# A change to a kernel

A Trainium2 kernel in raw Bass. Each change is traced through the code before it is run; then its result is given, and at the end why.

## The kernel

This version passes the check below. Parts that the changes do not touch are left out, as marked.

~~~python
from contextlib import ExitStack
import concourse.bass as bass
from concourse import mybir
F32 = mybir.dt.float32
BF16 = mybir.dt.bfloat16
U32 = mybir.dt.uint32
ACT = mybir.ActivationFunctionType
ALU = mybir.AluOpType
AX_X = mybir.AxisListType.X
P = 128
HALF = 512
EPS = 1e-5
LIMIT = 7.0
ALPHA = 1.702
STEP_CAP = 30.0
def decoder_layer(nc, t, out):
    B, S, D = t["x"].shape
    DI = t["W_dt"].shape[0]
    N = t["A_log"].shape[1]
    KTAPS = t["conv_w"].shape[1]
    PAD = KTAPS - 1
    E = t["gate_wT"].shape[1]
    I = t["mlp2_wT"].shape[1]
    LK = t["ctxT"].shape[1] // B
    DK, CT, TT = D // P, DI // P, S // P
    NH = S // HALF
    TH = TT // NH
    KEYS = LK // 2
    ALLK = B * LK
    assert NH == 2 and DK == 2 and I == 2 * P and LK % 2 == 0 and KEYS <= P and E * NH == N
    bd = nc.dram_tensor("b_rows", (B * N, S), F32, kind="Internal").ap()
# ... lines 32 to 38 left out
    with ExitStack() as ctx:
        def sb(name, shape, dt=F32):
            return ctx.enter_context(nc.sbuf_tensor(name, shape, dt))
        def sem(name):
            return ctx.enter_context(nc.semaphore(name))
# ... lines 44 to 46 left out
        w_x = sb("w_x", [P, CT, 2 * N])
        conv_w = sb("conv_w_sb", [P, CT, KTAPS])
        chan = sb("chan", [P, 3, CT])
        a_neg = sb("a_neg", [P, CT * N])
        w1 = sb("w1", [P, E * DK * 2 * I], BF16)
        w2 = sb("w2", [P, E * 2 * D])
        bias1 = sb("bias1", [P, E * 4])
        bias2 = sb("bias2", [64, D])
# ... lines 55 to 59 left out
        w_qo = sb("w_qo", [P, DK, D])
        rows = sb("rows", [64, S])
        ident = sb("ident", [P, P])
        ident16 = sb("ident16", [P, P], BF16)
        ones = bias2[0:1, 0:P]
# ... lines 65 to 70 left out
        xc = sb("xc", [P, CT, S])
        dt = sb("dt", [P, CT, S])
        dtu = sb("dtu", [P, CT, S])
        b_bc = sb("b_bc", [P, NH, HALF])
        c_tok = sb("c_tok", [P, TT, N])
# ... lines 76 to 78 left out
        work = sb("work", [P, 10240])
        wbc = sb("wbc", [P, 2, HALF])
        res = sb("res", [P, TH, D])
# ... lines 82 to 89 left out
        h = work[:, 0:4096].rearrange("p (c d t) -> p c d t", c=2, d=CT)
        dbu = work[:, 4096:6144].rearrange("p (r t) -> p r t", r=4)
        ex_g = work[:, 6144:7168].rearrange("p (j t) -> p j t", j=2)
        ex_t = work[:, 7168:8192].rearrange("p (j t) -> p j t", j=2)
# ... lines 94 to 103 stand in the diff
        nf = work[:, 5120:6144].bitcast(BF16).rearrange("p (a d) -> p a d", a=TT)
        o = [6144]
        def small(*shape):
            n = 1
            for extent in shape:
# ... lines 109 to 113 left out
        lg16 = small(TT, E // 2).bitcast(BF16)
        lg, m8, i8f, comb = (small(TT, E) for _ in range(4))
        i8 = small(TT, 8).bitcast(U32)
        tw = small(4, TT)
        tden = small(1, TT)[:, 0, :]
        eq = small(2, TT, E)
        o = [0]
# ... lines 121 to 127 stand in the diff
        vT = ctxT
        fbias = part(4 * DK).rearrange("p (n k) -> p n k", n=4)
        bq = part(DK).rearrange("p (k n) -> p k n", n=1)
        o_row = part(D)
        ob_row = part(D)[0:1, :]
        a_log = part(CT * N)
# ... lines 134 to 145 stand in the diff
        w_fold = sem("w_fold")
        w_late = sem("w_late")
        passed = sem("passed")
        consts = sem("consts")
        shift_set = sem("shift_set")
        act_scaled = sem("act_scaled")
        dve_scaled = sem("dve_scaled")
        fold_ready = sem("fold_ready")
        fold_kept = sem("fold_kept")
        fold_stored = sem("fold_stored")
# ... lines 156 to 159 left out
        b_stored = sem("b_stored")
# ... lines 161 to 170 left out
        act_freed = sem("act_freed")
        dve_freed = sem("dve_freed")
        conv_done = sem("conv_done")
# ... lines 174 to 179 stand in the diff
        dbu_ready = sem("dbu_ready")
        scan_done = sem("scan_done")
        hT_ready = sem("hT_ready")
# ... lines 183 to 185 left out
        l_ready = sem("l_ready")
        t_ready = sem("t_ready")
        neg_ready = sem("neg_ready")
        lin_ready = sem("lin_ready")
        u_ready = sem("u_ready")
        a_ready = sem("a_ready")
        aw_ready = sem("aw_ready")
        p2_ready = sem("p2_ready")
# ... lines 194 to 207 left out
        halves = range(NH)
        jobs_a = ([("T", k, c) for c in halves for k in range(DK)] +
                  [("X", d, c) for d in range(CT) for c in halves] +
                  [("B", 0, c) for c in halves] + [("C", 0, 0)] +
                  [("S", d, c) for d in range(CT) for c in halves])
        jobs_c = ([("Z", d, c) for d in range(CT) for c in halves] +
                  [("Y", d, c) for d in range(CT) for c in halves] +
                  [("O", a, 0) for a in range(TT)] +
                  [("T2", k, c) for c in halves for k in range(DK)] +
                  [("Q", a, 0) for a in range(TT)] +
                  [("PT", k, c) for c in halves for k in range(2)] +
# ... lines 219 to 224 stand in the diff
        index, freed = {}, {}
        for i, job in enumerate(jobs_a + jobs_c):
            mine = job[0] in by_act
            n_freed[mine] += 1
            index[job], freed[job] = i + 1, (mine, n_freed[mine])
        def wait_apart(eng, sem, value):
            eng.wait_ge(sem, value)
            eng.sem_inc(passed, 1)
        def wait_mm(eng, b, job):
            eng.wait_ge(mm_ready, b * n_jobs + index[job])
        def wait_freed(eng, b, job):
            mine, n = freed[job]
            eng.wait_ge(act_freed if mine else dve_freed, b * n_freed[mine] + n)
        def bank_of(job):
            jobs = jobs_a if job in jobs_a else jobs_c
            return ps[:, jobs.index(job) % 8, :]
        FOLD_LOADS = 6 + 1 + 1 + 4
        fold_jobs = ([("WQH", k, 0) for k in range(DK)] + [("c", k, c) for k in range(DK) for c in range(2)] +
                     [("k", k, c) for k in range(DK) for c in range(2)] +
                     [("v", k, c) for k in range(DK) for c in range(2)] +
                     [("KQ", k, c) for k in range(DK) for c in range(2)] +
                     [("KROW", 0, c) for c in range(2)] + [("WQO", k, 0) for k in range(DK)] +
# ... lines 247 to 252 stand in the diff
        def unit(b, hf, it, par, c):
            return b * units_row + hf * (units_row // 2) + it * 4 + par * 2 + c
        def state(b, hf, it, par):
            return b * N + hf * (N // 2) + it * 2 + par
        ITS = N // 4
        DBU_CREDIT, SCAN_CREDIT, HT_CREDIT, AW_CREDIT, A_CREDIT, P2_CREDIT = 8, 4, 2, 4, 2, 4
# ... lines 259 to 279 left out
        def _(sp):
# ... lines 281 to 305 left out
            sp.dma_start(vod.rearrange("(b p) f -> p b f", p=KEYS),
                         vo_all.rearrange("p (b f) -> p b f", b=B)).then_inc(fold_stored, 16)
            sp.dma_start(k_rowd.rearrange("b (o f) -> o b f", o=1), k_row.rearrange("o (b f) -> o b f", b=B)
                         ).then_inc(fold_stored, 16)
            sp.wait_ge(fold_stored, 3 * 16)
            def phase_a(b):
# ... lines 312 to 315 left out
                sp.dma_start(kq[:, :, :], kqd[bass.ds(b * P, P), :].rearrange("p (k f) -> p k f", k=DK)
                             ).then_inc(kv_loaded, 16)
                sp.dma_start(vo[:, :, :], vod[bass.ds(b * KEYS, KEYS), :].rearrange("p (k f) -> p k f", k=2)
# ... lines 319 to 325 stand in the diff
                    wait_apart(sp, out_stored, (bp * 2 + hf) * 16 + STORE_CREDIT)
                    sp.dma_start(res[:, :, :],
                                 x2d[bass.ds(bp * S + hf * HALF, HALF), :].rearrange("(a p) d -> p a d", p=P)
                                 ).then_inc(res_loaded, 16)
                def store_out(hf):
                    wait_apart(sp, out_ready, bp * 2 + hf + 1)
                    sp.dma_start(out_rows[bass.ds(bp * S + hf * HALF, HALF), :].rearrange("(a p) d -> p a d", p=P),
                                 res[:, :, :]).then_inc(out_stored, 16)
# ... lines 334 to 367 left out
        def _(pool):
# ... lines 369 to 373 left out
            pool.memset(ones, 1.0).then_inc(consts, 1)
            pool.memset(minus_half[:, :], -0.5).then_inc(consts, 1)
            pool.iota(iota[:, 0, :], [[1, E]], base=0, channel_multiplier=0,
                      allow_small_or_imprecise_dtypes=True).then_inc(consts, 1)
            pool.wait_ge(consts, 1)
            pool.affine_select(out=ident[:, :], in_=ident[:, :], compare_op=ALU.not_equal, fill=1.0, base=0,
                               pattern=[[-1, P]], channel_multiplier=1).then_inc(consts, 1)
            pool.wait_ge(consts, 5)
            pool.tensor_copy(ident16[:, :], ident[:, :]).then_inc(consts, 1)
            def norm_scale(n):
                pool.wait_ge(ve_ready, n + 1)
                pool.tensor_tensor(rstd[:, :], ve[:, :], minus_half[:, :], ALU.pow).then_inc(rstd_ready, 1)
# ... lines 386 to 393 stand in the diff
                                           ALU.mult).then_inc(dtu_ready, 1)
            def loop(b, bp):
                def weigh(hf, it, par, c):
                    s = unit(bp, hf, it, par, c)
                    if c == 0:
                        pool.wait_ge(wbc_loaded[1 - par], (bp * 2 * ITS + hf * ITS + it) * 16 + 16 * par)
                    wait_apart(pool, p2_ready, s - 5 + P2_CREDIT)
                    pool.wait_ge(a_ready, s - 1 + A_CREDIT)
                    pool.tensor_tensor(ex_a[:, c, :], ex_l[:, c, :], wbc[:, 1 - par, :],
                                       ALU.mult).then_inc(aw_ready, 1)
                def body(hf, it, par, c, first):
                    if b is not None:
                        pool.wait_ge(b_loaded[c], state(b, hf, it, par) * 16 + 16)
                        pool.wait_ge(dtu_ready, b * CT * NH + CT * NH)
                        for d in range(CT):
                            pool.wait_ge(scan_done, unit(b, hf, it, par, c) * CT + d + 1)
                            pool.tensor_tensor(dbu[:, d, :], dtu[:, d, c * HALF:(c + 1) * HALF],
                                               b_bc[:, c, :], ALU.mult).then_inc(dbu_ready, 1)
# ... lines 412 to 421 left out
            def phase_c(b):
                for d in range(CT):
                    for c in halves:
                        wait_freed(pool, b, ("Y", d, c))
                        cols = slice(c * HALF, (c + 1) * HALF)
# ... lines 427 to 433 left out
        def _(act):
            act.sem_inc(g_ready, 1)
            act.sem_inc(l_ready, 1)
            for dst, name in ((qwT, "qWT"), (cwT, "cWT"), (kwT, "kWT"), (vwT, "vWT"), (owT, "oWT")):
                act.dma_start(dst, t[name].rearrange("(k p) f -> p k f", p=P)).then_inc(w_fold, 16)
            act.dma_start(hwb[:, :, 0:D], t["hW"].rearrange("(k p) f -> p k f", p=P)).then_inc(w_fold, 16)
            act.dma_start(hwb[:, :, D:D + 1], t["hb"].rearrange("(k p o) -> p k o", p=P, o=1),
                          allow_slow_non_contiguous=True).then_inc(w_fold, 16)
            act.dma_start(ctxT, t["ctxT"].rearrange("(k p) f -> p k f", p=P)).then_inc(w_fold, 16)
            for i, name in enumerate(("qb", "cb", "kb", "vb")):
                act.dma_start(fbias[:, i, :], t[name].rearrange("(k p) -> p k", p=P),
                              allow_slow_non_contiguous=True).then_inc(w_fold, 16)
            act.dma_start(ob_row, t["ob"].rearrange("(a f) -> a f", a=1)).then_inc(w_fold, 16)
            act.wait_ge(w_early, 9 * 16)
            act.activation(a_neg[:, :], a_log, ACT.Exp).then_inc(act_scaled, 1)
# ... lines 449 to 478 stand in the diff
                    wait_mm(act, b, job)
                    act.activation(xnT[:, k, c * HALF:(c + 1) * HALF], bank_of(job), ACT.Copy
                                   ).then_inc(act_freed, 1)
                def conv_in(d):
                    for c in halves:
                        wait_mm(act, b, ("X", d, c))
                        act.activation(xp[:, d % 2, PAD + c * HALF:PAD + (c + 1) * HALF],
# ... lines 486 to 507 stand in the diff
                    act.wait_ge(shift_set, 3)
                    act.wait_ge(dve_scaled, 5)
                def body(hf, it, par, c):
                    def decay(d):
                        wait_apart(act, scan_done, unit(b, hf, it, par, c) * CT + d + 3)
                        act.activation(ps[:, d % 2, :], dt[:, d, c * HALF:(c + 1) * HALF], ACT.Exp,
                                       scale=a_neg[:, bass.ds(it * 2 + (d * N + hf * (N // 2) + par), 1)]
                                       ).then_inc(exp_ready, 1)
                    def gate_in():
                        wait_apart(act, a_ready, s - 1 + A_CREDIT)
                        wait_apart(act, p1_ready, s * 2 + 1)
                        act.activation(ex_g[:, c, :], ps[:, 4, :], ACT.Relu, scale=-1.0,
                                       bias=bias1[:, bass.ds(col, 1)]).then_inc(g_ready, 1)
                    def linear_in():
                        wait_apart(act, aw_ready, s - 1 + AW_CREDIT)
                        wait_apart(act, p1_ready, s * 2 + 2)
                        act.activation(ex_l[:, c, :], ps[:, 5, :], ACT.Relu, scale=-1.0,
                                       bias=bias1[:, bass.ds(col + 2, 1)]).then_inc(l_ready, 1)
                    def gate_tanh_():
                        wait_apart(act, g_ready, s + 2)
                        act.activation(ex_t[:, c, :], ex_g[:, c, :], ACT.Tanh, scale=-ALPHA / 2,
                                       bias=shift[:, 1:2]).then_inc(t_ready, 1)
                    def negated():
                        wait_apart(act, t_ready, s + 1)
                        act.activation(ex_g[:, c, :], ex_g[:, c, :], ACT.Identity, bias=shift[:, 0:1]
                                       ).then_inc(neg_ready, 1)
                    def linear():
                        wait_apart(act, l_ready, s + 2)
                        act.activation(ex_l[:, c, :], ex_l[:, c, :], ACT.Relu, scale=-1.0,
                                       bias=shift[:, 2:3]).then_inc(lin_ready, 1)
                    if bp is not None:
# ... lines 539 to 549 stand in the diff
                            for c in halves:
                                body(hf, it, par, c)
            def phase_c(b):
                for i, (_, d, c) in enumerate(jobs_c[0:8]):
# ... lines 554 to 562 left out
                for a in range(TT):
                    act.wait_ge(negm_ready, b * TT + a + 1)
                    act.activation(probs[:, a, :], bank_of(("Q", a, 0))[:, 0:LK], ACT.Exp, scale=float(D) ** -0.5,
                                   bias=negm[:, a:a + 1], accum_out=rsum[:, a:a + 1]).then_inc(act_freed, 1)
# ... lines 567 to 589 left out
        def _(dve):
# ... lines 591 to 603 left out
            def norm(b, n, dst, done):
# ... lines 605 to 612 left out
                dve.tensor_scalar(ve[:, :], mv[:, :, 1], EPS, None, ALU.add).then_inc(ve_ready, 1)
                dve.wait_ge(rstd_ready, b * 4 + n + 1)
                for a in range(TT):
                    dve.tensor_scalar(dst[:, a, 0:D], xt[:, a, :], mv[:, a, 0:1], rstd[:, a:a + 1],
                                      ALU.subtract, ALU.mult).then_inc(done, 1)
            def phase_a(b):
                links[0] = 0
                norm(b, 0, xn, xn_ready)
                if isinstance(b, int):
# ... lines 622 to 642 stand in the diff
                        dve.wait_ge(conv_done, base + k)
                        dve.scalar_tensor_tensor(v, xp[:, d % 2, k:k + S], conv_w[:, d, k:k + 1], v,
# ... lines 645 to 679 stand in the diff
                    ta = (1 - c) * TH + a
                    n = it * 2 + (hf * (N // 2) + par - (1 if c == 0 else 0))
                    dve.wait_ge(hT_ready, u * TH + a + 1)
                    dve.scalar_tensor_tensor(stage[:, ta, :], ps[:, 2 + a % 2, :], c_tok[:, ta, bass.ds(n, 1)],
                                             stage[:, ta, :], ALU.mult, ALU.add).then_inc(hT_used, 1)
                def finalize(hf):
                    dve.wait_ge(p2_ready, unit(bp, hf, ITS - 1, 1, 1) + 1 + P2_CREDIT)
                    dve.tensor_copy(mix[:, 0:HALF], ps[:, 6, :])
                    dve.tensor_copy(mix[:, HALF:2 * HALF], ps[:, 7, :]).then_inc(mix_taken, 1)
                    dve.wait_ge(mix_taken, bp * 2 + hf + 2)
                    flat16 = xc16[:, hf * TH:(hf + 1) * TH, :].rearrange("p a d -> p (a d)")
                    dve.tensor_tensor(mix[:, :], mix[:, :], flat16, ALU.add).then_inc(mix_added, 1)
# ... lines 692 to 694 left out
                    dve.tensor_tensor(flat, mix[:, :], flat, ALU.add).then_inc(out_ready, 1)
                    wait_apart(dve, out_ready, bp * 2 + hf + 1)
                def body(hf, it, par, c, first):
                    if b is not None:
                        u = unit(b, hf, it, par, c)
                    if bp is not None:
                        s = unit(bp, hf, it, par, c)
                    for d in range(CT):
                        if b is not None:
                            dve.wait_ge(exp_ready, u * CT + d + 1)
                            dve.wait_ge(dbu_ready, u * CT + d + 1 + DBU_CREDIT)
                            start = 0.0 if c == 0 else h[:, 0, d, HALF - 1:HALF]
# ... lines 707 to 712 stand in the diff
                        if b is not None and not (hf == 0 and first):
                            accumulate(hf, it, par, c, d)
# ... lines 715 to 723 stand in the diff
                    for a in range(TH):
                        accumulate(1, ITS, 0, 0, a)
                if bp is not None:
                    finalize(1)
            def phase_c(b):
                for job in jobs_c[0:8]:
                    _, d, c = job
                    cols = slice(c * HALF, (c + 1) * HALF)
                    dve.wait_ge(gate_tanh, b * CT * NH + d * NH + c + 1)
                    dve.scalar_tensor_tensor(dt[:, d, cols], dt[:, d, cols], 1.0, bank_of(job),
                                             ALU.add, ALU.mult).then_inc(dve_freed, 1)
                for job in jobs_c[8:16]:
                    _, d, c = job
                    cols = slice(c * HALF, (c + 1) * HALF)
# ... lines 738 to 792 left out
                for n in range(2):
                    ins = dve.tensor_tensor(eq[:, n, :, :], eq[:, n, :, :],
                                            tw[:, 2 + n, :].rearrange("p (a o) -> p a o", o=1).broadcast_to([P, TT, E]),
                                            ALU.mult)
                link(b, ins)
                dve.tensor_tensor(comb[:, :, :], eq[:, 0, :, :], eq[:, 1, :, :], ALU.add).then_inc(comb_ready, 1)
                if isinstance(b, int):
                    per_row[0] = links[0]
            over_rows(dve, phase_a, loop, phase_c)
# ... lines 802 to 833 stand in the diff
                return mm
            def free_bank(b, jobs, job):
                i = jobs.index(job)
                if i >= 8:
                    wait_freed(pe, b, jobs[i - 8])
            def transposes(b, job, src, idn, n_norm):
                _, k, c = job
                bank = bank_of(job)
                for a in range(TH):
                    mm = pe.transpose(bank[:, a * P:(a + 1) * P], src[:, c * TH + a, k * P:(k + 1) * P], idn[:, :])
                return mm
            def phase_a(b):
                if not isinstance(b, int):
# ... lines 847 to 853 stand in the diff
                        transposes(b, ("T", k, c), xn, ident, 0).then_inc(mm_ready, 1)
                if isinstance(b, int):
                    pe.wait_ge(w_early, 9 * 16)
                for d in range(CT):
                    for c in halves:
                        job = ("X", d, c)
                        free_bank(b, jobs_a, job)
# ... lines 861 to 877 stand in the diff
                        job = ("S", d, c)
                        free_bank(b, jobs_a, job)
                        product(bank_of(job), [(w_dt[:, k, d * P:(d + 1) * P], xc[:, k, c * HALF:(c + 1) * HALF])
                                               for k in range(CT)]).then_inc(mm_ready, 1)
                wait_freed(pe, b, ("B", 0, NH - 1))
                wait_freed(pe, b, ("S", CT - 1, NH - 1))
            def loop(b, bp):
                if bp is not None:
                    wait_freed(pe, bp, ("CT", 0, NH - 1))
                    pe.wait_ge(dve_scaled, 5)
                def transpose_states(u, c, tiles):
                    for a in tiles:
                        pe.wait_ge(hT_used, u * TH + a + 1)
                        for d in range(CT):
                            mm = pe.transpose(ps[:, 2 + a % 2, d * P:(d + 1) * P],
# ... lines 893 to 900 left out
                def down_product(s, c, col):
                    pe.wait_ge(aw_ready, s + 1 + AW_CREDIT)
                    for a in range(TH):
                        mm = pe.matmul(ps[:, 6 + a // 2, (a % 2) * D:(a % 2 + 1) * D],
                                       ex_a[:, c, a * P:(a + 1) * P], w2[:, bass.ds(col, D)],
                                       start=False, stop=True, skip_group_check=True)
                    mm.then_inc(p2_ready, 1)
                def body(hf, it, par, c, first):
                    if bp is not None:
                        s = unit(bp, hf, it, par, c)
                        wcol = (it * 2 + par) * (DK * 2 * I) + c * P
                        for g, taken in ((0, g_ready), (1, l_ready)):
                            pe.wait_ge(taken, s + 1)
                            for k in range(DK):
                                mm = pe.matmul(ps[:, 4 + g, :], w1[:, bass.ds(wcol + (k * 2 * I + g * I), P)],
                                               nfT[:, k, hf * HALF:(hf + 1) * HALF],
                                               start=(k == 0), stop=(k == DK - 1))
                            mm.then_inc(p1_ready, 1)
# ... lines 919 to 931 stand in the diff
                        transpose_states(u, c, range(2))
                windows(pe, body)
# ... lines 934 to 940 stand in the diff
                    pe.wait_ge(mix_taken, b * 2 + 1)
                for job in jobs_c[0:8]:
                    _, d, c = job
                    product(bank_of(job), [(w_in[:, k, DI + d * P:DI + (d + 1) * P], xnT[:, k, c * HALF:(c + 1) * HALF])
                                           for k in range(DK)]).then_inc(mm_ready, 1)
                for job in jobs_c[8:16]:
                    _, d, c = job
                    free_bank(b, jobs_c, job)
                    for a in range(TH):
                        mm = pe.transpose(bank_of(job)[:, a * P:(a + 1) * P],
# ... lines 951 to 966 left out
                for a in range(TT):
# ... lines 968 to 971 left out
                    dst = bank_of(job)[:, 0:LK]
# ... lines 973 to 1030 left out
    E, I2, D = v[ffn + "mlp1_weight"].shape
# ... lines 1032 to 1054 left out
~~~

## The check

Each version is built for the chip and then run in the instruction-level simulator with its race detector on. The run must end, and the outputs must be finite and agree with the reference within bounds. A version can fail by a data race, a semaphore race, a deadlock, NaN or inf, wrong values, a read of memory that it has not written, or a refusal by the build. The simulator fills memory that was never written with NaN and refuses most reads of bytes that still belong to an earlier tile.

## Change 1, to the kernel above

~~~diff
--- before.py
+++ after.py
@@ -94,10 +94,10 @@
         ex_l = work[:, 8192:9216].rearrange("p (j t) -> p j t", j=2)
         ex_a = work[:, 9216:10240].rearrange("p (j t) -> p j t", j=2)
         xp = dtu[:, :, :].rearrange("p a s -> p (a s)")[:, 0:2 * (PAD + S)].rearrange("p (r s) -> p r s", r=2)
-        conv = work[:, 0:2048].rearrange("p (r t) -> p r t", r=2)
-        tanh = work[:, 2048:4096].rearrange("p (r t) -> p r t", r=2)
-        soft = work[:, 4096:5120].rearrange("p (r t) -> p r t", r=2)
-        b_sb = work[0:N, 5120:6144]
+        soft = work[:, 0:CT * NH * HALF].rearrange("p (r t) -> p r t", r=CT * NH)
+        bc_sb = work[0:2 * N, 4096:4096 + S]
+        TANH_AT = 8192
+        tanh = work[:, TANH_AT:TANH_AT + 2 * S].rearrange("p (r t) -> p r t", r=2)
         probs = work[:, 0:TT * LK].rearrange("p (a k) -> p a k", a=TT)
         probsT = work[:, 2048:4096].rearrange("p (k t) -> p k t", k=2)
         square = work[:, 4096:5120].bitcast(BF16).rearrange("p (a d) -> p a d", a=TT)
@@ -121,7 +121,9 @@
         def part(n):
             o[0] += n
             return work[:, o[0] - n:o[0]]
-        qwT, cwT, kwT, vwT, owT = (part(DK * D).rearrange("p (k f) -> p k f", k=DK) for _ in range(5))
+        qwT, cwT = (res[:, i * 2:i * 2 + 2, :] for i in range(2))
+        kwT, vwT = (b_bc[:, i, :].rearrange("p (k f) -> p k f", k=DK) for i in range(2))
+        owT = part(DK * D).rearrange("p (k f) -> p k f", k=DK)
         hwb = part(DK * (D + 1)).rearrange("p (k f) -> p k f", k=DK)
         wqh = part(DK * D).rearrange("p (k f) -> p k f", k=DK)
         ctxT, cT, kT = (part(DK * ALLK).rearrange("p (k f) -> p k f", k=DK) for _ in range(3))
@@ -134,12 +136,12 @@
         xc_flat = xc[:, :, :].rearrange("p a s -> p (a s)")
         stats = xc_flat[:, S:S + 6 * TT].rearrange("p (a n) -> p a n", n=6)
         mv = xc_flat[:, S + 6 * TT:S + 8 * TT].rearrange("p (a n) -> p a n", n=2)
-        bias1_raw = xc_flat[:, 0:E * 2].bitcast(BF16)
-        bias2_raw = xc_flat[:, P:P + D // 2].bitcast(BF16)
+        bias1_raw = wbc[:, 0, 0:E * 2].bitcast(BF16)
+        bias2_raw = wbc[:, 1, 0:D // 2].bitcast(BF16)
         kq_all = part(DK * ALLK).rearrange("p (b k f) -> p b k f", b=B, k=DK)
         k_row = part(ALLK)[0:1, :]
         vo_all = dt[:, :, :].rearrange("p a s -> p (a s)")[0:KEYS, E * D:E * D + 2 * B * D]
-        assert o[0] <= 10240
+        assert o[0] <= TANH_AT
         w2_raw = dt[:, :, :].rearrange("p a d -> p (a d)")[:, 0:E * D].bitcast(BF16)
         ps = ctx.enter_context(nc.psum_tensor("ps", [P, 8, HALF], F32))
         w_early = sem("w_early")
@@ -174,6 +176,7 @@
         tanh_done = sem("tanh_done")
         xc_ready = sem("xc_ready")
         cap_ready = sem("cap_ready")
+        soft_exp = sem("soft_exp")
         soft_ready = sem("soft_ready")
         dtu_ready = sem("dtu_ready")
         exp_ready = sem("exp_ready")
@@ -219,6 +222,8 @@
                   [("V", a, 0) for a in range(TT)] +
                   [("N", k, c) for c in halves for k in range(DK)] + [("G", 0, 0)] +
                   [("CT", 0, c) for c in halves])
+        jobs_s = jobs_a[-CT * NH:]
+        BATCH = CT * NH - 2
         by_act = ("T", "X", "B", "T2", "Q", "PT", "N", "CT")
         n_jobs = len(jobs_a) + len(jobs_c)
         n_freed = {True: 0, False: 0}
@@ -247,6 +252,7 @@
                      [("OROW", 0, 0)] + [("VO", i, 0) for i in range(2 * B)])
         KCH = ALLK // 2
         assert KCH <= HALF
+        FOLD_BANK = 4 + CT * NH
         def fold_at(job):
             return fold_jobs.index(job) + 1
         units_row = N * NH
@@ -319,7 +325,7 @@
                              ).then_inc(kv_loaded, 16)
                 sp.dma_start(rows[0:1, 0:LK], k_rowd[bass.ds(b, 1), :]).then_inc(kv_loaded, 16)
                 wait_freed(sp, b, ("B", 0, NH - 1))
-                sp.dma_start(bd[bass.ds(b * N, N), :], b_sb).then_inc(b_stored, 16)
+                sp.dma_start(bd[bass.ds(b * N, N), :], bc_sb[0:N, :]).then_inc(b_stored, 16)
                 wait_apart(sp, b_stored, b * 16 + 16)
             def loop(b, bp):
                 def load_res(hf):
@@ -386,8 +392,7 @@
             def phase_a(b):
                 norm_scale(b * 4)
                 pool.memset(xp[:, :, 0:PAD], 0.0).then_inc(pad_ready, 1)
-                for d in range(CT):
-                    for c in halves:
+                for _, d, c in jobs_s[0:BATCH]:
                         wait_freed(pool, b, ("S", d, c))
                         cols = slice(c * HALF, (c + 1) * HALF)
                         pool.tensor_tensor(dtu[:, d, cols], dt[:, d, cols], xc[:, d, cols],
@@ -449,30 +454,32 @@
             act.wait_ge(act_scaled, 1)
             act.activation(a_neg[:, :], a_neg[:, :], ACT.Copy, scale=-1.0).then_inc(act_scaled, 1)
             act.activation(w_out[:, :, :], w_out[:, :, :], ACT.Copy, scale=0.5).then_inc(act_scaled, 1)
-            act.wait_ge(w_fold, (FOLD_LOADS + 1) * 16)
-            for i, (what, k, c) in enumerate(fold_jobs):
-                bank = ps[:, i % 8, :]
-                keys = slice(c * KCH, (c + 1) * KCH)
-                act.wait_ge(fold_ready, i + 1)
-                if what == "WQH":
-                    act.activation(wqh[:, k, :], bank[:, 0:D], ACT.Copy)
-                    last = act.activation(bq[:, k, :], bank[:, D:D + 1], ACT.Identity, bias=fbias[:, 0, k:k + 1])
-                elif what in "ckv":
-                    dst = {"c": cT, "k": kT, "v": vT}[what]
-                    last = act.activation(dst[:, k, keys], bank[:, 0:KCH], ACT.Identity,
-                                          bias=fbias[:, 1 + "ckv".index(what), k:k + 1])
-                elif what == "KQ":
-                    last = act.activation(kq_all[:, c * (B // 2):(c + 1) * (B // 2), k, :],
-                                          bank[:, 0:KCH].rearrange("p (b f) -> p b f", b=B // 2), ACT.Copy)
-                elif what == "KROW":
-                    last = act.activation(k_row[:, keys], bank[0:1, 0:KCH], ACT.Copy)
-                elif what == "WQO":
-                    last = act.activation(w_qo[:, k, :], bank[:, 0:D], ACT.Copy)
-                elif what == "OROW":
-                    last = act.activation(o_row[0:1, :], bank[0:1, 0:D], ACT.Copy)
-                else:
-                    last = act.activation(vo_all[:, k * D:(k + 1) * D], bank[0:KEYS, 0:D], ACT.Copy)
-                last.then_inc(fold_kept, 1)
+            def keep_folded(first, last_one):
+                act.wait_ge(w_fold, (FOLD_LOADS + 1) * 16)
+                for i in range(first, min(last_one, len(fold_jobs))):
+                    what, k, c = fold_jobs[i]
+                    bank = ps[:, (FOLD_BANK + i) % 8, :]
+                    keys = slice(c * KCH, (c + 1) * KCH)
+                    act.wait_ge(fold_ready, i + 1)
+                    if what == "WQH":
+                        act.activation(wqh[:, k, :], bank[:, 0:D], ACT.Copy)
+                        last = act.activation(bq[:, k, :], bank[:, D:D + 1], ACT.Identity, bias=fbias[:, 0, k:k + 1])
+                    elif what in "ckv":
+                        dst = {"c": cT, "k": kT, "v": vT}[what]
+                        last = act.activation(dst[:, k, keys], bank[:, 0:KCH], ACT.Identity,
+                                              bias=fbias[:, 1 + "ckv".index(what), k:k + 1])
+                    elif what == "KQ":
+                        last = act.activation(kq_all[:, c * (B // 2):(c + 1) * (B // 2), k, :],
+                                              bank[:, 0:KCH].rearrange("p (b f) -> p b f", b=B // 2), ACT.Copy)
+                    elif what == "KROW":
+                        last = act.activation(k_row[:, keys], bank[0:1, 0:KCH], ACT.Copy)
+                    elif what == "WQO":
+                        last = act.activation(w_qo[:, k, :], bank[:, 0:D], ACT.Copy)
+                    elif what == "OROW":
+                        last = act.activation(o_row[0:1, :], bank[0:1, 0:D], ACT.Copy)
+                    else:
+                        last = act.activation(vo_all[:, k * D:(k + 1) * D], bank[0:KEYS, 0:D], ACT.Copy)
+                    last.then_inc(fold_kept, 1)
             def phase_a(b):
                 for job in jobs_a[0:4]:
                     _, k, c = job
@@ -486,22 +493,28 @@
                                        bank_of(("X", d, c)), ACT.Copy).then_inc(act_freed, 1)
                 def silu_tanh(d):
                     act.wait_ge(conv_done, b * CT * KTAPS + (d + 1) * KTAPS)
-                    act.activation(tanh[:, d % 2, :], conv[:, d % 2, :], ACT.Tanh).then_inc(tanh_done, 1)
+                    act.activation(tanh[:, d % 2, :], xc[:, d, :], ACT.Tanh).then_inc(tanh_done, 1)
                 conv_in(0)
                 conv_in(1)
                 for d in range(CT):
                     silu_tanh(d)
                     if d + 2 < CT:
                         conv_in(d + 2)
+                    if isinstance(b, int) and d:
+                        keep_folded((d - 1) * 8, d * 8 if d < CT - 1 else len(fold_jobs))
+                if isinstance(b, int):
+                    act.wait_ge(fold_stored, 3 * 16)
                 for c in halves:
                     wait_mm(act, b, ("B", 0, c))
-                    act.activation(b_sb[:, c * HALF:(c + 1) * HALF], bank_of(("B", 0, c))[0:N, :], ACT.Copy
+                    act.activation(bc_sb[:, c * HALF:(c + 1) * HALF], bank_of(("B", 0, c))[0:2 * N, :], ACT.Copy
                                    ).then_inc(act_freed, 1)
-                for i in range(CT * NH):
-                    act.wait_ge(cap_ready, b * CT * NH + i + 1)
-                    act.activation(soft[:, i % 2, :], soft[:, i % 2, :], ACT.Exp).then_inc(soft_ready, 1)
-                    act.wait_ge(soft_ready, b * 2 * CT * NH + 2 * i + 1)
-                    act.activation(soft[:, i % 2, :], soft[:, i % 2, :], ACT.Ln, bias=1.0).then_inc(soft_ready, 1)
+                for batch in (range(BATCH), range(BATCH, CT * NH)):
+                    for i in batch:
+                        act.wait_ge(cap_ready, b * CT * NH + i + 1)
+                        act.activation(soft[:, i, :], soft[:, i, :], ACT.Exp).then_inc(soft_exp, 1)
+                    for i in batch:
+                        act.wait_ge(soft_exp, b * CT * NH + i + 1)
+                        act.activation(soft[:, i, :], soft[:, i, :], ACT.Ln, bias=1.0).then_inc(soft_ready, 1)
                 wait_freed(act, b, ("S", CT - 1, NH - 1))
             def loop(b, bp):
                 if bp is not None:
@@ -539,11 +552,19 @@
                         s = unit(bp, hf, it, par, c)
                         col = it * 8 + (par * 4 + c)
                     expert = (gate_in, linear_in, gate_tanh_, negated, linear) if bp is not None else ()
-                    for i in range(max(CT, len(expert))):
-                        if b is not None and i < CT:
-                            decay(i)
-                        if i < len(expert):
-                            expert[i]()
+                    if b is not None:
+                        decay(0)
+                        decay(1)
+                    for step in expert[0:2]:
+                        step()
+                    if b is not None:
+                        decay(2)
+                    for step in expert[2:3]:
+                        step()
+                    if b is not None:
+                        decay(3)
+                        for step in expert[3:5]:
+                            step()
                 for hf in range(2):
                     with act.Fori(0, ITS) as it:
                         for par in range(2):
@@ -622,21 +643,12 @@
                     dve.wait_ge(w_early, 9 * 16)
                     dve.tensor_scalar(conv_w[:, :, :], conv_w[:, :, :], 0.5, None, ALU.mult).then_inc(dve_scaled, 1)
                     dve.tensor_scalar(chan[:, 0, :], chan[:, 0, :], 0.5, None, ALU.mult).then_inc(dve_scaled, 1)
-                    dve.wait_ge(w_late, 7 * 16)
-                    dve.tensor_scalar(w2[:, :], w2_raw, -0.5, None, ALU.mult).then_inc(dve_scaled, 1)
-                    dve.tensor_copy(bias2[32:32 + E, :], bias2_raw[32:32 + E, :]).then_inc(dve_scaled, 1)
-                    dve.tensor_scalar(bias1[:, :], bias1_raw[:, :], -1.0, LIMIT, ALU.mult, ALU.add
-                                      ).then_inc(dve_scaled, 1)
-                    dve.wait_ge(dve_scaled, 5)
-                    dve.wait_ge(consts, 6)
-                    dve.wait_ge(fold_stored, 3 * 16)
+                    dve.wait_ge(dve_scaled, 2)
                 def convolve(d):
                     wait_freed(dve, b, ("X", d, NH - 1))
                     if d == 0:
                         dve.wait_ge(pad_ready, b + 1)
-                    if d >= 2:
-                        dve.wait_ge(xc_ready, b * CT + d - 1)
-                    v, base = conv[:, d % 2, :], b * CT * KTAPS + d * KTAPS
+                    v, base = xc[:, d, :], b * CT * KTAPS + d * KTAPS
                     dve.tensor_scalar(v, xp[:, d % 2, 0:S], conv_w[:, d, 0:1], chan[:, 0, d:d + 1],
                                       ALU.mult, ALU.add).then_inc(conv_done, 1)
                     for k in range(1, KTAPS):
@@ -645,35 +657,48 @@
                                                  ALU.mult, ALU.add).then_inc(conv_done, 1)
                 def silu(d):
                     dve.wait_ge(tanh_done, b * CT + d + 1)
-                    dve.scalar_tensor_tensor(xc[:, d, :], tanh[:, d % 2, :], 1.0, conv[:, d % 2, :],
+                    dve.scalar_tensor_tensor(xc[:, d, :], tanh[:, d % 2, :], 1.0, xc[:, d, :],
                                              ALU.add, ALU.mult).then_inc(xc_ready, 1)
                 convolve(0)
                 for d in range(CT):
                     if d + 1 < CT:
                         convolve(d + 1)
                     silu(d)
+                if isinstance(b, int):
+                    dve.wait_ge(w_late, 7 * 16)
+                    dve.tensor_scalar(w2[:, :], w2_raw, -0.5, None, ALU.mult).then_inc(dve_scaled, 1)
+                    dve.tensor_copy(bias2[32:32 + E, :], bias2_raw[32:32 + E, :]).then_inc(dve_scaled, 1)
+                    dve.tensor_scalar(bias1[:, :], bias1_raw[:, :], -1.0, LIMIT, ALU.mult, ALU.add
+                                      ).then_inc(dve_scaled, 1)
+                    dve.wait_ge(dve_scaled, 5)
+                    dve.wait_ge(fold_stored, 3 * 16)
                 wait_mm(dve, b, ("C", 0, 0))
-                dve.tensor_copy(c_tok[:, :, :].rearrange("p a n -> p (a n)"),
-                                bank_of(("C", 0, 0))[:, 0:TT * N]).then_inc(dve_freed, 1)
+                dve.tensor_copy(c_tok[:, :, :],
+                                bank_of(("C", 0, 0)).rearrange("p (a n) -> p a n", n=2 * N)[:, 0:TT, N:2 * N]
+                                ).then_inc(dve_freed, 1)
                 dve.memset(stage[:, :, :], 0.0)
                 def cap(i):
                     job = ("S", i // NH, i % NH)
                     wait_mm(dve, b, job)
-                    if i >= 2:
-                        wait_freed(dve, b, ("S", (i - 2) // NH, i % NH))
-                    dve.tensor_scalar(soft[:, i % 2, :], bank_of(job), chan[:, 1, i // NH:i // NH + 1], STEP_CAP,
+                    dve.tensor_scalar(soft[:, i, :], bank_of(job), chan[:, 1, i // NH:i // NH + 1], STEP_CAP,
                                       ALU.add, ALU.min).then_inc(cap_ready, 1)
                 def step(i):
                     d, c = i // NH, i % NH
-                    dve.wait_ge(soft_ready, b * 2 * CT * NH + 2 * i + 2)
+                    dve.wait_ge(soft_ready, b * CT * NH + i + 1)
                     dve.scalar_tensor_tensor(dt[:, d, c * HALF:(c + 1) * HALF], bank_of(("S", d, c)),
-                                             chan[:, 1, d:d + 1], soft[:, i % 2, :],
+                                             chan[:, 1, d:d + 1], soft[:, i, :],
                                              ALU.add, ALU.max).then_inc(dve_freed, 1)
-                cap(0)
+                for i in range(BATCH):
+                    cap(i)
                 for i in range(CT * NH):
-                    if i + 1 < CT * NH:
-                        cap(i + 1)
+                    if BATCH <= i + 2 < CT * NH:
+                        cap(i + 2)
                     step(i)
+                for i in range(BATCH, CT * NH):
+                    d, c = i // NH, i % NH
+                    wait_freed(dve, b, ("S", d, c))
+                    dve.tensor_tensor(dtu[:, d, c * HALF:(c + 1) * HALF], dt[:, d, c * HALF:(c + 1) * HALF],
+                                      xc[:, d, c * HALF:(c + 1) * HALF], ALU.mult).then_inc(dtu_ready, 1)
             def loop(b, bp):
                 def accumulate(hf, it, par, c, a):
                     u = unit(b, hf, it, par, c) - 1
@@ -707,6 +732,13 @@
                             dve.tensor_tensor_scan(h[:, c, d, :], ps[:, d % 2, :], dbu[:, d, :], start,
                                                    ALU.mult, ALU.add).then_inc(scan_done, 1)
                         if bp is not None and d == CT - 1:
+                            if b is None:
+                                wait_apart(dve, t_ready, s + 1)
+                                dve.tensor_scalar(ex_g[:, c, :], ex_g[:, c, :], LIMIT, None, ALU.subtract
+                                                  ).then_inc(neg_ready, 1)
+                                dve.wait_ge(l_ready, s + 2)
+                                dve.tensor_scalar(ex_l[:, c, :], ex_l[:, c, :], 2 * LIMIT, -1.0, ALU.min, ALU.mult
+                                                  ).then_inc(lin_ready, 1)
                             wait_apart(dve, neg_ready, s + 1)
                             dve.scalar_tensor_tensor(ex_t[:, c, :], ex_t[:, c, :], 1.0, ex_g[:, c, :],
                                                      ALU.add, ALU.mult).then_inc(u_ready, 1)
@@ -715,9 +747,10 @@
                     if bp is not None:
                         wait_apart(dve, lin_ready, s + 1)
                         dve.wait_ge(u_ready, s + 1)
-                        dve.scalar_tensor_tensor(ex_l[:, c, :], ex_l[:, c, :], 1.0 - LIMIT, ex_t[:, c, :],
+                        dve.scalar_tensor_tensor(ex_l[:, c, :], ex_l[:, c, :],
+                                                 1.0 - LIMIT if b is not None else 1.0 + LIMIT, ex_t[:, c, :],
                                                  ALU.add, ALU.mult).then_inc(a_ready, 1)
-                        if hf == 1 and first:
+                        if hf == 1 and isinstance(it, int) and par * NH + c == (0 if b is not None else 1):
                             finalize(0)
                 windows(dve, body)
                 if b is not None:
@@ -802,32 +835,35 @@
         @block.tensor
         def _(pe):
             pe.sem_inc(p2_ready, P2_CREDIT)
-            pe.wait_ge(w_fold, (FOLD_LOADS + 1) * 16)
-            pe.wait_ge(consts, 6)
-            for i, (what, k, c) in enumerate(fold_jobs):
-                bank = ps[:, i % 8, :]
-                cols = slice(k * P, (k + 1) * P)
-                keys = slice(c * KCH, (c + 1) * KCH)
-                need = {"WQH": 0, "c": 0, "k": fold_at(("c", 1, 1)), "v": fold_at(("k", 1, 1)),
-                        "KQ": fold_at(("k", 1, 1)), "KROW": fold_at(("k", 1, 1)), "WQO": fold_at(("WQH", 1, 0)),
-                        "OROW": fold_at(("WQH", 1, 0)), "VO": fold_at(("OROW", 0, 0))}[what]
-                need = max(need, i - 7)
-                if need:
-                    pe.wait_ge(fold_kept, need)
-                pairs = {"WQH": lambda: [(qwT[:, q, cols], hwb[:, q, :]) for q in range(DK)],
-                         "c": lambda: [(cwT[:, q, cols], ctxT[:, q, keys]) for q in range(DK)],
-                         "k": lambda: [(kwT[:, q, cols], cT[:, q, keys]) for q in range(DK)],
-                         "v": lambda: [(vwT[:, q, cols], cT[:, q, keys]) for q in range(DK)],
-                         "KQ": lambda: [(wqh[:, q, cols], kT[:, q, keys]) for q in range(DK)],
-                         "KROW": lambda: [(bq[:, q, :], kT[:, q, keys]) for q in range(DK)],
-                         "WQO": lambda: [(wqh[:, q, cols], owT[:, q, :]) for q in range(DK)],
-                         "OROW": lambda: [(bq[:, q, :], owT[:, q, :]) for q in range(DK)] + [(ones[0:1, 0:1], ob_row)],
-                         "VO": lambda: [(vT[:, q, k * KEYS:(k + 1) * KEYS], owT[:, q, :]) for q in range(DK)]
-                               + [(ones[0:1, 0:KEYS], o_row[0:1, :])]}[what]()
-                for n, (left, right) in enumerate(pairs):
-                    dst = bank[0:left.shape[1], 0:right.shape[1]]
-                    mm = pe.matmul(dst, left, right, start=(n == 0), stop=(n == len(pairs) - 1))
-                mm.then_inc(fold_ready, 1)
+            def fold():
+                pe.wait_ge(w_fold, (FOLD_LOADS + 1) * 16)
+                pe.wait_ge(consts, 6)
+                for i, (what, k, c) in enumerate(fold_jobs):
+                    bank = ps[:, (FOLD_BANK + i) % 8, :]
+                    cols = slice(k * P, (k + 1) * P)
+                    keys = slice(c * KCH, (c + 1) * KCH)
+                    need = {"WQH": 0, "c": 0, "k": fold_at(("c", 1, 1)), "v": fold_at(("k", 1, 1)),
+                            "KQ": fold_at(("k", 1, 1)), "KROW": fold_at(("k", 1, 1)), "WQO": fold_at(("WQH", 1, 0)),
+                            "OROW": fold_at(("WQH", 1, 0)), "VO": fold_at(("OROW", 0, 0))}[what]
+                    need = max(need, i - 7)
+                    if i < 8:
+                        wait_freed(pe, 0, jobs_a[FOLD_BANK + i - 8])
+                    if need:
+                        pe.wait_ge(fold_kept, need)
+                    pairs = {"WQH": lambda: [(qwT[:, q, cols], hwb[:, q, :]) for q in range(DK)],
+                             "c": lambda: [(cwT[:, q, cols], ctxT[:, q, keys]) for q in range(DK)],
+                             "k": lambda: [(kwT[:, q, cols], cT[:, q, keys]) for q in range(DK)],
+                             "v": lambda: [(vwT[:, q, cols], cT[:, q, keys]) for q in range(DK)],
+                             "KQ": lambda: [(wqh[:, q, cols], kT[:, q, keys]) for q in range(DK)],
+                             "KROW": lambda: [(bq[:, q, :], kT[:, q, keys]) for q in range(DK)],
+                             "WQO": lambda: [(wqh[:, q, cols], owT[:, q, :]) for q in range(DK)],
+                             "OROW": lambda: [(bq[:, q, :], owT[:, q, :]) for q in range(DK)] + [(ones[0:1, 0:1], ob_row)],
+                             "VO": lambda: [(vT[:, q, k * KEYS:(k + 1) * KEYS], owT[:, q, :]) for q in range(DK)]
+                                   + [(ones[0:1, 0:KEYS], o_row[0:1, :])]}[what]()
+                    for n, (left, right) in enumerate(pairs):
+                        dst = bank[0:left.shape[1], 0:right.shape[1]]
+                        mm = pe.matmul(dst, left, right, start=(n == 0), stop=(n == len(pairs) - 1))
+                    mm.then_inc(fold_ready, 1)
             def product(bank, pairs):
                 for n, (left, right) in enumerate(pairs):
                     mm = pe.matmul(bank, left, right, start=(n == 0), stop=(n == len(pairs) - 1))
@@ -847,7 +883,7 @@
                     wait_freed(pe, b - 1, ("CT", 0, NH - 1))
                     wait_freed(pe, b - 1, ("G", 0, 0))
                 else:
-                    pe.wait_ge(fold_kept, len(fold_jobs))
+                    pe.wait_ge(consts, 6)
                 for c in halves:
                     pe.wait_ge(xn_ready, b * 2 * TT + (c + 1) * TH)
                     for k in range(DK):
@@ -861,17 +897,21 @@
                         wait_freed(pe, b, ("T", DK - 1, c))
                         product(bank_of(job), [(w_in[:, k, d * P:(d + 1) * P], xnT[:, k, c * HALF:(c + 1) * HALF])
                                                for k in range(DK)]).then_inc(mm_ready, 1)
+                if isinstance(b, int):
+                    fold()
+                    pe.wait_ge(fold_kept, len(fold_jobs))
                 pe.wait_ge(xc_ready, b * CT + CT)
                 for c in halves:
                     job = ("B", 0, c)
                     free_bank(b, jobs_a, job)
-                    product(bank_of(job)[0:N, :], [(w_x[:, d, 0:N], xc[:, d, c * HALF:(c + 1) * HALF])
+                    product(bank_of(job)[0:2 * N, :], [(w_x[:, d, :], xc[:, d, c * HALF:(c + 1) * HALF])
                                                    for d in range(CT)]).then_inc(mm_ready, 1)
                 job = ("C", 0, 0)
                 free_bank(b, jobs_a, job)
-                for a in range(TT):
-                    mm = product(bank_of(job)[:, a * N:(a + 1) * N],
-                                 [(xc[:, d, a * P:(a + 1) * P], w_x[:, d, N:2 * N]) for d in range(CT)])
+                wait_freed(pe, b, ("B", 0, NH - 1))
+                for a in range(TT):
+                    mm = pe.transpose(bank_of(job)[:, a * 2 * N:(a + 1) * 2 * N], bc_sb[:, a * P:(a + 1) * P],
+                                      ident[0:2 * N, 0:2 * N])
                 mm.then_inc(mm_ready, 1)
                 for d in range(CT):
                     for c in halves:
@@ -919,13 +959,14 @@
                     if b is not None and not (hf == 0 and first):
                         transpose_states(unit(b, hf, it, par, c) - 1, 1 - c, range(2, TH))
                     if bp is not None:
-                        if isinstance(it, int) and par == 0 and c == 1:
+                        lag = 1 if b is not None else 2
+                        place = par * NH + c - lag
+                        if isinstance(it, int) and place == 0:
                             bias_product(hf)
-                        if not first:
-                            down_product(s - 1, 1 - c, (it * 2 + par) * (2 * D) + (c - 1) * D
-                                         if c == 0 else (it * 2 + par) * (2 * D))
+                        if not isinstance(it, int) or place >= 0:
+                            down_product(s - lag, (c - lag) % NH, it * (4 * D) + place * D)
                         elif hf == 1:
-                            down_product(s - 1, 1 - c, (2 * E - 1) * D)
+                            down_product(s - lag, (c - lag) % NH, (2 * E + place) * D)
                     if b is not None:
                         u = unit(b, hf, it, par, c)
                         pe.wait_ge(scan_done, u * CT + CT + SCAN_CREDIT)
@@ -934,7 +975,8 @@
                 if b is not None:
                     transpose_states(unit(b, 1, ITS - 1, 1, 1), 1, range(2, TH))
                 if bp is not None:
-                    down_product(unit(bp, 1, ITS - 1, 1, 1), 1, (2 * E - 1) * D)
+                    for c in range(1 if b is not None else 0, NH):
+                        down_product(unit(bp, 1, ITS - 1, 1, c), c, (2 * E - NH + c) * D)
             def phase_c(b):
                 pe.wait_ge(hT_used, unit(b, 1, ITS - 1, 1, 1) * TH + TH + HT_CREDIT)
                 if not isinstance(b, int):
~~~

### Trace

1. Hunks in order.
 - work: `soft` becomes eight slots, `bc_sb` is 4096:5120, `tanh` 8192:10240, and `conv` is gone.
 - Fold weights move to `res` and `b_bc`, and the raw biases to `wbc`.
 - New semaphore `soft_exp`; `jobs_s`, `BATCH`, `FOLD_BANK`.
 - SP stores `bc_sb[0:N]`. Pool makes only part of `dtu`.
 - ACT: `keep_folded` inside phase_a, batched Exp and Ln, reordered expert steps, no negate/linear when `b is None`.
 - DVE: convolves in `xc`, scales weights later, writes the last `dtu` blocks, and takes negate/linear when `b is None`.
 - PE: fold after the X jobs, C by transposing `bc_sb`, down products lag by 1 or 2.

2. Sizes. `h` gives CT=4, and S=1024 gives TT=8, TH=4, D=256. `w2_raw` and `vo_all` in `dt` fit E=8, N=16, so ITS=4 and units_row=32. LK is not printed. The moved weights lower `part` by 2048 columns, and the assert bounds it at 8192, below `tanh`. `res` holds 2x2x256 and `b_bc` 2x512, which fit qwT/cwT and kwT/vwT exactly.

3. Fold banks. FOLD_BANK=12, so fold i takes bank (4+i)%8, and for i<8 it waits for jobs_a[4+i], an X job in that same bank. Later ones wait `fold_kept` i-7. There are 31 fold jobs; ACT keeps 0..7, 8..15 and 16..30 after tanh of d=1, 2, 3. Before fold 7 is kept, conv_in(3) has freed X 6 and 7. PE's X products need only T frees and, in row 0, `w_early`. No cycle in the printed lines. The fold now depends on the first norm; SP loads of x are in lines left out, so their order against `sp.wait_ge(fold_stored, 3 * 16)` cannot be settled.

4. Does removing `dve.wait_ge(xc_ready, b * CT + d - 1)` expose a `tanh` slot? ACT writes tanh(2) into slot 0 after conv_done reaches 3*KTAPS. convolve(2) follows silu(0) on DVE, a strict FIFO by the Trainium skill's ScalarE/VectorE/GpSimdE queue rule, so silu(0) has read the slot. `xc` in place: silu waits `tanh_done`. The stats in xc[:, 1] are read by the norm before X can exist. Closed.

5. The removed `dve.wait_ge(consts, 6)`: DVE waits on `rstd_ready`, which Pool raises after `pool.wait_ge(consts, 5)`; PE keeps its own wait of 6. `iota` and `ident` stay covered.

6. B and C. B writes 32 PSUM partitions, and ACT copies them to `bc_sb` after `fold_stored`. PE waits for B freed and transposes [32,128] to [128,32], 8x32=256 columns of a bank. `c_tok` takes columns 16:32 of each block, which are C. Pool's `dbu` later covers these columns, but S frees and `b_loaded` come after both readers. Closed.

7. Softplus. Caps 0..5, then at i=4 cap(6), at i=5 cap(7). ACT does Exp 0..5, Ln 0..5, then 6 and 7. step(i) waits 8b+i+1. The S jobs hold eight distinct banks, the last needing C freed, which DVE does before any cap. No deadlock.

8. `dtu_ready` now gets six increments from Pool and two from DVE. The visible wait is for `b * CT * NH + CT * NH`, all eight, and the next row's increments lie behind the loop. It can be met in only one way. `neg_ready` changes owner only after DVE has seen all of ACT's increments.

9. Algebra for `b is None`. ex_g-7 replaces the Identity with shift 0 (value left out, consistent with -LIMIT). min(ex_l,14)*-1 plus 1+7 equals clamp+1, the same as before. In-place writes wait `t_ready` s+1 and `l_ready` s+2, the latter with its credit of one. Sound.

10. Lag columns. For lag 2, first trip it=0: places -2,-1 skip at hf 0 and take blocks 14, 15 at hf 1; places 0,1 take 0,1. A middle trip it=2, par=0, c=0 gives 8-2=6. The tail does blocks 14, 15. finalize(0) at par*NH+c=1 follows PE's down(15) in body 17, before the bias product in body 18. Values and progress hold.

11. Is `ex_a` still protected with lag 2? Pool's body s weighs unit v=s-2: it uses `wbc[1 - par]`, and its `a_ready` wait of s-1+2 means units through s-2 are done. It writes `ex_a[:, c, :]`, whose previous holder is unit v-2. The reader of that holder is PE's down_product(v-2).

12. Does the `p2_ready` wait close it? `wait_apart(pool, p2_ready, s - 5 + P2_CREDIT)` is s-1; with the credit of 4 it asks for s-5 = v-3 finished down products, i.e. units 0..v-4. Unit v-2 is not covered.

13. What ordered it with lag 1? PE's body v-1 ran down(v-2), and body v then ran the p1 matmuls of v. aw(v) waits a(v), which waits ACT, which waits p1(v). PE's in-order completion put down(v-2) before p1(v), so the write was safe by that chain.

14. With lag 2, body v runs p1(v) first and only then down(v-2). Take the last row, counting units from its start, v=4: PE does p1(4), then down(2). p1(4) releases gate_in and linear_in, tanh, DVE's negate, linear, u and a(4). Pool body 6 then sees a for unit 4 and p2 only through unit 0, and writes ex_a[:, 0, :] while nothing has shown that down(2), reading ex_a[:, 0, :], is over.

15. Can another wait help? linear_in(4) waits aw(2), the producer side only. DVE's a(4) waits t, l, neg, lin and u of unit 4, none raised by PE after down(2). p1(5) is not needed by a(4). `wbc_loaded` concerns the weight rows. Pool lines 412 to 421 are left out, but `weigh` is printed whole and no wait in it names unit v-2. The Trainium skill's overview says engines are ordered only by semaphores, so the write and the read are unordered.

16. Weighing. The fold move, the buffer moves and the softplus batching close on printed lines, apart from SP's unseen x load. The drain window with `b is None` lets Pool overwrite `ex_a` with PE's lag-2 read unordered. It is slow to happen in time, but the race detector should report the pair. Forecast: a data race between Pool's `ex_a` write and PE's down product in the last window.

Verdict before the run: it fails with a data race (chance of passing: 25 in 100).

### Result

The version failed with a data race.

~~~text
RaceCondition: Single-core race (core 0)
WRITE(work) without proper synchronization with prior op READ(work) which is PE instruction #4080, but this WRITE is only synchronized with PE instructions through #4075.
Prior Instruction I-9323 :  PE Matmult wait:S[aw_ready]>=101 out=[dt.float32@ps_set+3072:[[4096, 128], [1, 256]]] in=[dt.float32@w2_set:[[4096, 128], [1, 256]], dt.float32@work_set+9216:[[10240, 128], [1, 128]]] start_tensor_calc=False stop_tensor_calc=True tile_size=(128, 128) tile_position=(0, 0) 
Current Instruction I-1700 :  PL TensorTensor wait:S[a_ready]>=R[Pool_tmp_1697] out=[dt.float32@work_set+9216:[[10240, 128], [1, 512]]] in=[dt.float32@work_set+8192:[[10240, 128], [1, 512]], dt.float32@wbc_set+512:[[1024, 128], [1, 512]]] op=AluOpType.mult  update:S[aw_ready]++1
~~~

## Trying a fix

Steps 11 to 15 found this. In the PE line, aw_ready>=101 is 96+1+AW_CREDIT, so down_product(96) reads work at 9216, ex_a[:, 0, :]; the Pool line overwrites that slot, whose next unit is 98. The p2_ready wait must cover v-2, hence s - 3.

~~~diff
--- before.py
+++ after.py
@@ -403,5 +403,5 @@
                     if c == 0:
                         pool.wait_ge(wbc_loaded[1 - par], (bp * 2 * ITS + hf * ITS + it) * 16 + 16 * par)
-                    wait_apart(pool, p2_ready, s - 5 + P2_CREDIT)
+                    wait_apart(pool, p2_ready, s - 3 + P2_CREDIT)
                     pool.wait_ge(a_ready, s - 1 + A_CREDIT)
                     pool.tensor_tensor(ex_a[:, c, :], ex_l[:, c, :], wbc[:, 1 - par, :],
~~~

The wait now counts down products through s-4, the slot's last reader. PE issues that product by body v, and it needs only ex_a of unit v-2, so no cycle forms at either lag. The tail's units 30 and 31 need 28 and 29, issued in bodies 30 and 31. The remaining risk is a second fault that the first hid, likely in a buffer handed over on left-out lines. Chance of passing: 84 in 100.

The patched version passed the check.

The run confirms that the new wait closes the reported race and that the lag-2 schedule still ends with right values; it was not run on a chip. This cures the fault and keeps the change. Under lag 1 the new count adds no order; under lag 2 it gives up only the unsafe overlap. Issuing `down_product` ahead of the p1 matmuls would likely serve too. The forecast's "it needs only ex_a of unit v-2" is too narrow: in its body that product also queues behind the waits on `g_ready` and `l_ready`.

## Why change 1 failed

The deciding rule is in the code, where no wait covered the slot's reader, and in the Trainium skill's overview: engines synchronise only through semaphores. Before the change, PE's queue order put the down product of v-2 ahead of p1(v), on which Pool's write for v depends through ACT and DVE. A chip could therefore feed overwritten activations to the product, but how often is not known.

The trace in hindsight. Steps 11 to 15 decided it, and they hold. The trace's example, v=4 against down(2), is a later instance in the same row than the reported one: with `units_row = N * NH` at 32, the reader is the first unit of row 3. `vo_all` leaves no room in `dt` for a fifth row, so this is the last row, with `b is None`.

E=8 in step 2 was inferred from what fits in `dt`; the message's `w2` row of 4096 elements, E * 2 * D, bears it out. Step 9 leaned on `shift` values that are left out, and step 3 left the SP loads open. The patched version passes with the lag-2 schedule kept, which settles step 10's progress and the doubt about the x load for the simulator only.

To carry over. When a software-pipeline lag grows for one consumer, recount every wait that guards reuse of its input slots. A slot may have been protected only by the consumer's old place before another product on the same queue.
